# A change to a kernel

A Trainium2 kernel in raw Bass. Each change is traced through the code before it is run; then its result is given, and at the end why.

## The inputs

The reference program's inputs, by name, type and shape:

~~~text
L0_attn_x: float32 [4, 512, 256]
L0_attn_W_K: float32 [16, 128, 256]
L0_attn_W_Q: float32 [16, 128, 256]
L0_attn_W_V: float32 [16, 128, 256]
L0_attn_W_O: float32 [256, 2048]
L0_ffn_down_w: float32 [256, 128]
L0_ffn_down_b: float32 [128]
L0_ffn_up_w: float32 [128, 256]
L0_ffn_up_b: float32 [256]
L0_ffn_router_w: float32 [256, 8]
L0_ffn_router_b: float32 [8]
L0_ffn_shared_w1: float32 [128, 128]
L0_ffn_shared_b1: float32 [128]
L0_ffn_shared_w2: float32 [128, 128]
L0_ffn_shared_b2: float32 [128]
L0_ffn_core_w: float32 [256, 256]
L0_ffn_core_b: float32 [256]
L0_ffn_e0_w1: float32 [128, 128]
L0_ffn_e0_b1: float32 [128]
L0_ffn_e0_w2: float32 [128, 128]
L0_ffn_e0_b2: float32 [128]
L0_ffn_e1_w1: float32 [128, 256]
L0_ffn_e1_b1: float32 [256]
L0_ffn_e1_w2: float32 [256, 128]
L0_ffn_e1_b2: float32 [128]
L0_ffn_e2_w1: float32 [128, 384]
L0_ffn_e2_b1: float32 [384]
L0_ffn_e2_w2: float32 [384, 128]
L0_ffn_e2_b2: float32 [128]
L0_ffn_e3_w1: float32 [128, 512]
L0_ffn_e3_b1: float32 [512]
L0_ffn_e3_w2: float32 [512, 128]
L0_ffn_e3_b2: float32 [128]
L0_ffn_e4_w1: float32 [128, 128]
L0_ffn_e4_b1: float32 [128]
L0_ffn_e4_w2: float32 [128, 128]
L0_ffn_e4_b2: float32 [128]
L0_ffn_e5_w1: float32 [128, 256]
L0_ffn_e5_b1: float32 [256]
L0_ffn_e5_w2: float32 [256, 128]
L0_ffn_e5_b2: float32 [128]
L0_ffn_e6_w1: float32 [128, 384]
L0_ffn_e6_b1: float32 [384]
L0_ffn_e6_w2: float32 [384, 128]
L0_ffn_e6_b2: float32 [128]
L0_ffn_e7_w1: float32 [128, 512]
L0_ffn_e7_b1: float32 [512]
L0_ffn_e7_w2: float32 [512, 128]
L0_ffn_e7_b2: float32 [128]
L0_c: float32 [4, 256]
L0_wmod: float32 [256, 1536]
~~~

## The kernel

This version passes the check below. Parts that the changes do not touch are left out, as marked.

~~~python
from contextlib import ExitStack
import concourse.bass as bass
from concourse import mybir
F32 = mybir.dt.float32
F32R = mybir.dt.float32r
U32 = mybir.dt.uint32
ALU = mybir.AluOpType
ACT = mybir.ActivationFunctionType
AX = mybir.AxisListType
B, S, D, H, DH = 4, 512, 256, 16, 128
NU = B * H
NG = 4
HID = [128, 256, 384, 512, 128, 256, 384, 512]
NC = sum(HID) // 128
EXPERT = [e for e, h in enumerate(HID) for _ in range(h // 128)]
LAG = 3
EULER = 2.718281828459045
WARM = 56, 4, 24
INV = 1.0 / float(DH) ** 0.5
BIG = 3.0e38
F_W1, F_DOWN, F_CORE, F_SH1, F_SH2, F_UP, F_RT = 0, 2560, 2816, 3328, 3456, 3584, 3840
F_END = 3856
W2_END = NC * 128
C_ID, C_MASK, C_EXM, C_IOTA, C_COST, C_RB, C_ONE, C_END = 0, 128, 640, 800, 808, 816, 824, 832
B_DOWN, B_SH1, B_B1, B_SH2, B_END = 0, 1, 2, 22, 23
P_OFF = [0, 128, 384, 768]
S_AT = [(1, 0), (2, 256), (1, 128), (0, 0)]
S_ORDER = [(1, [0, 2]), (0, [3]), (2, [1])]
T_OFF = [0, 512, 1024, 896]
T_AT = [0, 0, 0, 384]
T_COLS = {0: (0, 512), 1: (512, 1024), 2: (1024, 1280)}
T_ORDER = [(2, [2]), (1, [1, 3]), (0, [0])]
def unit(u):
    return u // 16, (u % 16) // 4, u % 4
def attention_plan():
    pre, post = {}, {}
    def put(where, i, *events):
        where.setdefault(i, []).extend(events)
    put(post, 0, ("mg",), ("ms",), ("d0",))
    for b in (1, 2, 3):
        put(post, 3 * b - 3, ("lnp", b))
        put(pre, 3 * b - 2, ("lnn", b))
        put(post, 3 * b - 2, ("h", b, 0))
        put(post, 3 * b - 2 + (b > 1), ("h", b, 1))
    for n in range(4, 16):
        put(pre, 16 * (n // 4 - 1) + 5 + 2 * (n % 4), ("wh", n))
    for n in range(16, 20):
        put(pre, 34 + n, ("wh", n))
    for b in range(3):
        put(post, 53 + 4 * b, ("x2", b))
        put(pre, 54 + 4 * b, ("x2n", b))
        put(post, 54 + 4 * b, ("h2", b, 0))
        put(post, 55 + 4 * b, ("h2", b, 1))
    for b in range(2):
        put(post, 56 + 4 * b, ("r", b), *[("rp", b, c) for c in range(4)])
        put(post, 57 + 4 * b, ("ra", b))
        put(post, 58 + 4 * b, ("rb", b))
        put(post, 59 + 4 * b, ("wt", b))
    put(pre, 62, ("wh", 20), ("wh", 21))
    plan = [("b1",), ("mod0",), ("lnp", 0), ("wh", 0), ("wh", 1), ("lnn", 0), ("mod",),
            ("h", 0, 0), ("h", 0, 1), ("wh", 2), ("q", 0), ("k", 0), ("S", 0), ("q", 1), ("k", 1), ("norm", 0), ("wh", 3),
            ("v", 0, 0), ("v", 0, 1), ("T", 0)]
    for i in range(NU):
        if i + 1 < NU:
            plan.append(("S", i + 1))
        if i + 2 < NU:
            plan += [("q", i + 2), ("k", i + 2)]
        if i + 1 < NU:
            plan.append(("norm", i + 1))
        if i >= 2:
            plan.append(("wo", i // 2 - 1, i % 2))
        plan += pre.get(i, [])
        plan.append(("z", i))
        if i + 2 < NU:
            plan.append(("v", i // 2 + 1, i % 2))
        if i + 1 < NU:
            plan.append(("T", i + 1))
        plan += post.get(i, [])
        if i + 2 == NU:
            plan.append(("dn", 0))
    return plan
def ffn_plan():
    last = NU // 2 - 1
    at = {(0, 1): [("wh", 22), ("wo", last, 0), ("wo", last, 1), ("wl", 0), ("wl", 1), ("wl", 2), ("wl", 3)],
          (0, 3): [("x2", 3)], (0, 5): [("x2n", 3)], (0, 6): [("h2", 3, 0)], (0, 7): [("h2", 3, 1)],
          (0, 9): [("hs", 0, 0)], (0, 11): [("gx", 0, 0), ("hs", 0, 1)], (0, 13): [("gx", 0, 1)],
          (0, 14): [("r", 2)], (0, 15): [("dn", 1)], (0, 18): [("dta", 0)], (0, 19): [("dta", 1)],
          (0, 20): [("dta", 2), ("dt",)], (1, 6): [("D", 0)], (1, 12): [("wt", 2)], (1, 14): [("r", 3)],
          (2, 12): [("wt", 3)]}
    def put(t, j, *events):
        at.setdefault((t, j), []).extend(events)
    for t in range(2):
        for c in range(4):
            put(t, 16 + c, ("rp", t + 2, c))
        put(t + 1, 1, ("ra", t + 2))
        put(t + 1, 3, ("rb", t + 2))
    for t in range(1, B):
        put(t, 2, ("D", t), ("xb", t - 1))
        put(t, 6, ("o", t - 1))
        put(t, 8, ("up", t - 1, 0))
        put(t, 10, ("up", t - 1, 1))
        put(t, 11, ("hs", t, 0))
        put(t, 13, ("gx", t, 0), ("hs", t, 1))
        put(t, 15, ("gx", t, 1))
        if t + 1 < B:
            put(t, 17, ("dn", t + 1))
    put(B - 1, 18, ("xb", B - 1))
    chunks = B * (NC + 1)
    plan = []
    for n in range(chunks + LAG):
        if n < chunks:
            plan.append(("w1", n))
        if n >= LAG:
            plan.append(("w2", n - LAG))
        plan += at.get(divmod(n, NC + 1), [])
        if n >= LAG and EXP_OF(n - LAG) != EXP_OF(n - LAG + 1):
            t, e = EXP_OF(n - LAG)
            plan.append(("acc", t, e))
            if e and 8 * t + e + 3 < 8 * B:
                plan.append(("wl", 8 * t + e + 3))
    plan += [("o", B - 1), ("up", B - 1, 0), ("up", B - 1, 1)]
    return plan
def EXP_OF(n):
    t, j = divmod(n, NC + 1)
    return t, (0 if j == 0 else 1 + EXPERT[j - 1])
MISC = {"h": True, "q": True, "k": True, "v": True, "z": True, "wo": False, "h2": True, "r": False,
        "dn": True, "up": False, "wt": False, "D": False, "mg": False, "ms": False, "dt": False}
OWN = [("acc", B - 1, 8)]
def build(nc, x, ct, wmod, wat, wfa, wfb, cst, bcol, b2, ub, cb, out, scr, scw):
    plan = attention_plan() + ffn_plan()
    use, rd = {}, {}
    for ev in plan:
        if ev[0] in MISC:
# ... lines 134 to 143 left out
    wo_before = {}
    for ev in plan:
        if ev[0] in ("h", "h2"):
            wo_before[ev] = sum(1 for w in plan[:plan.index(ev)] if w[0] == "wo")
    with ExitStack() as ctx:
        def sb(name, cols, dt=F32, parts=128):
            return ctx.enter_context(nc.sbuf_tensor(name, [parts, cols], dt))
        def sem(name):
            return ctx.enter_context(nc.semaphore(name))
        hh, hl = sb("hh", 4096, F32R), sb("hl", 4096, F32R)
        W = [sb("W0", 8192, F32R), sb("W1", 8192, F32R)]
        X = sb("X", 4096)
        tmp = sb("tmp", 1024)
        fb = sb("fb", 1024)
        stage = sb("stage", 2048)
        cc = sb("cc", C_END)
# ... lines 160 to 163 left out
        modt = sb("modt", 32)
        sil = sb("sil", 24)
        mv = sb("mv", 8 + 24)
        rs = sb("rs", 16)
        sm = sb("sm", 4)
        nb = sb("nb", 4)
        ri = sb("ri", 4)
        wg = sb("wg", 128)
        rt = sb("rt", 256)
        ebase = sb("ebase", 32)
        ru = sb("ru", 32, U32)
# ... lines 175 to 178 left out
        with ExitStack() as att:
            def sa(name, cols, dt=F32):
                return att.enter_context(nc.sbuf_tensor(name, [128, cols], dt))
# ... lines 182 to 185 left out
            PB = sa("PB", 1280)
# ... lines 187 to 194 left out
        PS = [ctx.enter_context(nc.psum_tensor(f"S{n}", [128, 512], F32)) for n in range(3)]
        PT = [ctx.enter_context(nc.psum_tensor(f"T{n}", [128, 512], F32)) for n in range(2)] + [PS[2]]
        M = [ctx.enter_context(nc.psum_tensor(f"M{n}", [128, 512], F32)) for n in range(3)]
        ident = cc[:, C_ID:C_ID + 128]
        mask = cc[:, C_MASK:C_MASK + 512]
        s_x = [sem(f"s_x{b}") for b in range(B)]
# ... lines 201 to 204 left out
        mf, mh, me = sem("mf"), sem("mh"), sem("me")
        s_S, s_M, s_E, s_N, s_T = (sem(n) for n in ("s_S", "s_M", "s_E", "s_N", "s_T"))
        s_ph, s_pl = sem("s_ph"), sem("s_pl")
        s_v, s_a, s_mh = sem("s_v"), sem("s_a"), sem("s_mh")
        s_ve, s_r0, s_xn = sem("s_ve"), sem("s_r0"), sem("s_xn")
        s_lg, s_le, s_wg = sem("s_lg"), sem("s_le"), sem("s_wg")
        s_f1, s_gh, s_gl, s_o, s_ac = (sem(n) for n in ("s_f1", "s_gh", "s_gl", "s_o", "s_ac"))
        s_y, s_hs, s_xg, s_xl = (sem(n) for n in ("s_y", "s_hs", "s_xg", "s_xl"))
# ... lines 213 to 216 left out
        s_pa, s_oc = sem("s_pa"), sem("s_oc")
        s_ws = [sem(f"s_ws{t}") for t in range(B)]
        s_wb = [sem(f"s_wb{n}") for n in range(4)]
        s_fin, s_out = sem("s_fin"), sem("s_out")
        def bank(ev):
            return M[use[ev] % 3]
        def hT(b, k):
            s = slice(b * 1024 + k * 512, b * 1024 + k * 512 + 512)
            return hh[:, s], hl[:, s]
        def hTc(b, k, c):
            s = slice(b * 1024 + k * 512 + c * 128, b * 1024 + k * 512 + c * 128 + 128)
            return hh[:, s], hl[:, s]
        def wt(slot, at, n):
            return W[slot][:, at:at + n], W[slot][:, 4096 + at:4096 + at + n]
        def zs(h):
            return zt[:, h * 1024:h * 1024 + 512], zt[:, h * 1024 + 512:h * 1024 + 1024]
        def u_at(t):
            o = (t % 2) * 1024
            return ur[:, o:o + 512], ur[:, o + 512:o + 1024]
        def gx_at(t, k):
            o = (t % 2) * 1024 + k * 512
            return gxh[:, o:o + 512], gxl[:, o:o + 512]
        def u32(t):
            return stage[:, 512:1024] if t else u0[:]
        def acc_at(t):
            return stage[:, 1024 + (t % 2) * 512:1536 + (t % 2) * 512]
        def Gs(n):
            o = (n % 4) * 1024
            return Gr[:, o:o + 512], Gr[:, o + 512:o + 1024]
        def wb_at(i):
            o = (i % 2) * 512
            return (gab if i % 4 < 2 else tmp)[:, o:o + 512]
        def wT(t):
            return rows[0:8, 128 + (t % 2) * 512:640 + (t % 2) * 512]
        def xn_at(ev):
            return stage[:, 0:1024] if ev[:2] in (("h2", 3), ("x2n", 3)) else tmp[:]
        def lane(pair, a, n):
            return pair[0][:, a:a + n], pair[1][:, a:a + n]
        def piece(n):
            if n < 16:
                return wat[n // 4][:, (n % 4) * 1024:(n % 4) * 1024 + 1024], (n // 4) % 2, (n % 4) * 1024, 1024
            if n < 20:
                a = (n - 16) * 1024
                w = min(1024, F_END - a)
                return wfa[:, a:a + w], 0, a, w
            a = (n - 20) * 1024
            w = min(1024, W2_END - a)
            return wfb[:, a:a + w], 1, a, w
        def piece_after(n):
            if n < 8:
                return None
            if n < 20:
                return ("wo", 8 * (n // 4) - 9, 1)
            return ("v", NU // 2 - 1, 1)
        block = ctx.enter_context(nc.Block())
        @block.sync
        def _(sp):
            def load(n):
                src, _, _, w = piece(n)
                sp.dma_start(stage[:, (n % 2) * 1024:(n % 2) * 1024 + w], src).then_inc(s_st[n % 2], 16)
            def load_x(b):
                sp.dma_start(X[:, b * 1024:b * 1024 + 1024], x[:, b * 1024:b * 1024 + 1024]).then_inc(s_x[b], 16)
            load_x(0)
            load(0)
            sp.dma_start(cc[:, 0:128], cst[:, 0:128]).then_inc(s_id, 16)
            load(1)
            sp.dma_start(cc[:, 128:], cst[:, 128:]).then_inc(s_c, 16)
            sp.dma_start(X[:, 2048:4096], wmod[:, 1024:3072]).then_inc(s_wm2, 16)
            load_x(1)
            for ev in plan:
                if ev[0] == "ms":
                    sp.wait_ge(mf, use[ev] + 1)
                    load_x(2)
                    load_x(3)
                elif ev[0] == "wh":
                    n = ev[1]
                    if n + 2 < 23:
                        sp.wait_ge(s_wl, n) if n else sp.wait_ge(s_wd, 1)
                        load(n + 2)
                elif ev[0] == "wt":
                    t = ev[1]
                    sp.wait_ge(me, use[ev] + 1)
                    sp.dma_start(scw[8 * t:8 * t + 8, :], wT(t)).then_inc(s_ws[t], 16)
                elif ev[0] == "wl":
                    i = ev[1]
                    sp.wait_ge(s_ws[i // 8], 16)
                    if i < 2:
                        sp.wait_ge(me, use[("wo", NU // 2 - 1, 1)] + 1)
                    elif i < 4:
                        sp.wait_ge(mf, use[("h2", 2, 1)] + 1)
                    else:
                        sp.wait_ge(s_ac, acc_no[divmod(i - 4, 8)[0], (i - 4) % 8 + 1] + 1)
                    sp.dma_start(wb_at(i), scw[i:i + 1, :].broadcast_to([128, 512])).then_inc(s_wb[i % 4], 16)
                elif ev[0] == "up" and (ev[2] == 1 or ev[1] == B - 1):
                    _, t, c = ev
                    sp.wait_ge(s_fin, 2 * t + c + 1)
                    s = slice(t * 1024 + 512 * c * (t == B - 1), t * 1024 + 512 * (c + 1))
                    sp.dma_start(out[:, s], X[:, s]).then_inc(s_out, 16)
            sp.wait_ge(s_out, 16 * (B + 1))
        @block.gpsimd
        def _(pool):
# ... lines 318 to 324 left out
            for ev in plan:
                if ev[0] in ("lnp", "x2"):
                    if ln_no == 0:
                        pool.wait_ge(s_mh, 2)
                    pool.wait_ge(s_ve, ln_no + 1)
                    pool.tensor_tensor(rs[:, 4:8], rs[:, 0:4], rs[:, 12:16], ALU.pow).then_inc(s_r0, 1)
                    ln_no += 1
                if ev[0] == "mg":
# ... lines 333 to 338 left out
                if ev[0] == "acc" and ev[2] > 0 and ev not in OWN:
                    _, t, e = ev
                    i = 8 * t + e - 1
                    pool.wait_ge(s_ac, acc_no[(t, e)] + 1)
                    pool.wait_ge(s_pa, i) if i else None
                    pool.tensor_tensor(acc_at(t), acc_at(t), prod[:, (i % 2) * 512:(i % 2) * 512 + 512],
                                       ALU.add).then_inc(s_pa, 1)
                if ev[0] in ("rp", "ra"):
                    pool.wait_ge(s_lg, 2 * ev[1] + (1 if ev[0] == "rp" else 2))
                    if ev[0] == "rp":
                        w, dst, src = 8, rt[:, 64 + 8 * ev[2]:72 + 8 * ev[2]], rt[:, 32 + 8 * ev[2]:40 + 8 * ev[2]]
                    else:
                        w, dst, src = 4, rt[:, 168:172], rt[:, 160:164]
                    pool.tensor_tensor(dst, ebase[:, 0:w], src, ALU.pow).then_inc(s_le, 1)
                if ev[0] == "wh" and ev[1] >= 1:
                    n = ev[1]
# ... lines 355 to 367 left out
                if ev[0] == "hs":
# ... lines 369 to 372 left out
                    pool.wait_ge(s_xg, 2 * t + k)
                    pool.tensor_tensor(stage[:, 0:512], a.bitcast(F32), l.bitcast(F32), ALU.add).then_inc(s_hs, 1)
                if ev[0] == "xb":
                    t = ev[1]
# ... lines 377 to 379 left out
                    pool.wait_ge(s_xn, B + t + 1)
                    pool.wait_ge(s_g, 16)
                    pool.tensor_tensor(gob[:], oub[:], g, ALU.mult).then_inc(s_xb, 1)
                    pool.wait_ge(s_xb, 2 * t + 1)
                    y = X[:, t * 1024:t * 1024 + 1024].rearrange("p (a n) -> p a n", a=4)
                    gg = gob[:].rearrange("p (a n) -> p a n", a=1)
                    pool.tensor_tensor(y, y, gg.broadcast_to([128, 4, 256]), ALU.add).then_inc(s_xb, 1)
                if ev[0] == "up" and ev[1] < B - 1:
                    _, t, c = ev
                    y = X[:, t * 1024 + c * 512:t * 1024 + c * 512 + 512]
                    pool.wait_ge(s_xb, 2 * t + 2)
                    pool.wait_ge(me, use[ev] + 1)
                    pool.tensor_tensor(y, y, fb[:, c * 512:c * 512 + 512], ALU.add).then_inc(s_fin, 1)
        @block.scalar
        def _(act):
            act.dma_start(sil[:, 0:8], ct).then_inc(s_ct, 16)
            act.dma_start(PB[:, 0:1024], wmod[:, 0:1024]).then_inc(s_wm, 16)
            def exps(u, ns):
                for n in ns:
                    bk, chunks = S_ORDER[n]
                    act.wait_ge(s_M, 3 * u + n + 1)
                    if u > 0 and n == 0:
                        act.wait_ge(s_N, u)
                    for i in chunks:
                        w = 128 * (i + 1)
                        a = S_AT[i][1]
                        ins = act.activation(PB[:, P_OFF[i]:P_OFF[i] + w], PS[bk][:, a:a + w], ACT.Exp,
                                             bias=nb[:, i:i + 1], scale=-1.0, accum_out=sm[:, i:i + 1])
                    ins.then_inc(s_E, 1)
            for ev in plan:
# ... lines 410 to 416 left out
                elif kind == "wh":
# ... lines 418 to 420 left out
                    if piece_after(n):
                        act.wait_ge(mf, use[piece_after(n)] + 1)
                    act.copy(wt(slot, a, w)[0], stage[:, (n % 2) * 1024:(n % 2) * 1024 + w]).then_inc(s_wh, 1)
                elif kind in ("h", "h2"):
                    _, b, k = ev
# ... lines 426 to 429 left out
                    act.activation(hT(b, k)[0], bank(ev)[:], ACT.Identity,
                                   bias=modt[:, o + 4 * k + b:o + 4 * k + b + 1],
                                   scale=modt[:, o + 8 + 4 * k + b:o + 9 + 4 * k + b]).then_inc(mh, 1)
# ... lines 433 to 487 left out
        def _(pe):
            def mm3(o, lhs, rhs, start, stop, **kw):
                pe.matmul(o, lhs[0], rhs[0], start=start, stop=False, **kw)
                pe.matmul(o, lhs[0], rhs[1], start=False, stop=False, **kw)
                return pe.matmul(o, lhs[1], rhs[0], start=False, stop=stop, **kw)
            pe.wait_ge(s_z, 1)
            def warm(n):
                for _ in range(n):
                    pe.matmul(PT[0][:, 0:128], Dz[:], Dz[:], start=True, stop=True)
            warm(WARM[0])
            ln_no = 0
            for ev in plan:
# ... lines 500 to 530 left out
                elif kind in ("h", "h2"):
                    _, b, k = ev
                    if k == 0:
                        pe.wait_ge(s_xn, ln_no + 1)
# ... lines 535 to 578 left out
                elif kind == "T":
                    u = ev[1]
                    pe.wait_ge(s_N, u + 1)
                    for n, (bk, chunks) in enumerate(T_ORDER):
# ... lines 583 to 640 left out
                elif kind == "w2":
                    n = ev[1]
                    t, j = divmod(n, NC + 1)
                    X_ = acc_no[EXP_OF(n)]
# ... lines 645 to 674 left out
                elif kind == "wt":
                    t = ev[1]
                    pe.wait_ge(s_wg, t + 1)
# ... lines 678 to 700 left out
        def _(v):
            chain = [0]
            s_l = ctx.enter_context(nc.semaphore("s_l"))
            def link(ins):
                chain[0] += 1
                ins.then_inc(s_l, 1)
                v.wait_ge(s_l, chain[0])
            def bcast(ap, shape):
                return ap.broadcast_to(shape)
            def per(ap):
                return bcast(ap.rearrange("p (a n) -> p a n", n=1), [128, 4, 8])
            def stats(src, parts=4):
                for c in range(parts):
                    ins = v.bn_stats(mv[:, 8 + 6 * c:14 + 6 * c], src[:, 256 * c:256 * c + 256])
                link(ins)
                for c in range(parts):
                    ins = v.bn_aggr(mv[:, 2 * c:2 * c + 2], mv[:, 8 + 6 * c:14 + 6 * c])
                link(ins)
                v.tensor_scalar(rs[:, 0:4], mv[:, 1:8:2], 1e-5, None, ALU.add).then_inc(s_ve, 1)
            def normal(n, src, dst, parts=4):
                v.wait_ge(s_r0, n + 1)
                for c in range(parts):
                    ins = v.tensor_scalar(dst[:, 256 * c:256 * c + 256], src[:, 256 * c:256 * c + 256],
                                          mv[:, 2 * c:2 * c + 1], rs[:, 4 + c:5 + c], ALU.subtract, ALU.mult)
                ins.then_inc(s_xn, 1)
            def silu():
                v.wait_ge(s_ct, 16)
                v.wait_ge(s_sil, 1)
                link(v.tensor_scalar(sil[:, 16:24], sil[:, 8:16], 1.0, None, ALU.add))
                link(v.reciprocal(sil[:, 16:24], sil[:, 16:24]))
                v.tensor_tensor(sil[:, 16:24], sil[:, 16:24], sil[:, 0:8], ALU.mult).then_inc(s_sil, 1)
            ln_no = 0
            r_no = 0
# ... lines 734 to 736 left out
            for ev in plan:
# ... lines 738 to 769 left out
                elif kind in ("lnp", "x2"):
                    b = ev[1]
                    if kind == "lnp":
                        v.wait_ge(s_x[b], 16)
                    else:
                        v.wait_ge(s_y, 2 * (25 + 2 * b) + 2)
                    if ln_no:
                        v.wait_ge(s_xn, ln_no)
                    stats(X[:, b * 1024:b * 1024 + 1024])
                    if kind == "lnp" and b == 0:
                        silu()
                elif kind in ("lnn", "x2n"):
                    b = ev[1]
                    if ln_no == 7:
                        v.wait_ge(s_wl, 22)
                    elif ln_no:
                        v.wait_ge(mf, tmp_read[ln_no - 1])
                    normal(ln_no, X[:, b * 1024:b * 1024 + 1024], xn_at(ev))
                    ln_no += 1
                elif kind in ("h", "h2"):
                    _, b, k = ev
                    o = 0 if kind == "h" else 16
                    hi, lo = hT(b, k)
                    v.wait_ge(mh, rd[ev] + 1)
                    fbuf = fb[:, 512 * k:512 * k + 512]
                    v.wait_ge(s_y, wo_before[ev])
                    if fb_held[k]:
                        v.wait_ge(me, fb_held[k])
                    fb_held[k] = use[ev] + 1
                    link(v.tensor_scalar(fbuf, bank(ev)[:], modt[:, o + 8 + 4 * k + b:o + 9 + 4 * k + b],
                                         modt[:, o + 4 * k + b:o + 4 * k + b + 1], ALU.mult, ALU.add))
                    v.tensor_tensor(lo, fbuf, hi.bitcast(F32), ALU.subtract).then_inc(me, 1)
                elif kind in ("q", "k", "v", "z"):
                    v.wait_ge(mh, rd[ev] + 1)
                    if kind == "q":
                        hi, lo = qk[:, 0:512], qk[:, 512:1024]
# ... lines 806 to 828 left out
                elif kind == "norm":
                    u = ev[1]
                    v.wait_ge(s_E, 3 * u + 3)
                    link(v.reciprocal(ri[:], sm[:]))
                    for i in (1, 0, 2, 3):
# ... lines 834 to 843 left out
                elif kind == "wo":
# ... lines 845 to 855 left out
                    v.tensor_tensor(fb[:, c2 * 512:c2 * 512 + 512].rearrange("p (a n) -> p a n", a=2),
                                    bank(ev)[:].rearrange("p (a n) -> p a n", a=2), bcast(ga, [128, 2, 256]),
                                    ALU.mult).then_inc(me, 1)
                elif kind == "r":
                    b = ev[1]
                    v.wait_ge(mf, use[ev] + 1)
                    L = rt[:, 0:32]
                    L3 = L.rearrange("p (a n) -> p a n", a=4)
                    rb = cc[:, C_RB:C_RB + 8].rearrange("p (a n) -> p a n", a=1)
                    co = cc[:, C_COST:C_COST + 8].rearrange("p (a n) -> p a n", a=1)
                    v.tensor_tensor(L3, bank(ev)[:, 0:32].rearrange("p (a n) -> p a n", a=4),
                                    bcast(rb, [128, 4, 8]), ALU.add).then_inc(me, 1)
                    v.wait_ge(me, use[ev] + 1)
                    link(v.tensor_tensor(L3, L3, bcast(co, [128, 4, 8]), ALU.subtract))
                    mx = rt[:, 96:100]
                    link(v.tensor_reduce(mx, L3, AX.X, ALU.max))
                    e0 = rt[:, 32:64]
                    v.tensor_tensor(e0.rearrange("p (a n) -> p a n", a=4), L3, per(mx), ALU.subtract)\
                     .then_inc(s_lg, 1)
                elif kind == "ra":
                    v.wait_ge(s_le, 5 * r_no + 4)
                    mx = rt[:, 96:100]
                    pr = rt[:, 64:96]
                    pr3 = pr.rearrange("p (a n) -> p a n", a=4)
                    link(v.tensor_reduce(mx, pr3, AX.X, ALU.add))
                    link(v.reciprocal(mx, mx))
                    link(v.tensor_tensor(pr3, pr3, per(mx), ALU.mult))
                    for c in range(4):
                        ins = v.max(rt[:, 128 + 8 * c:136 + 8 * c], pr[:, 8 * c:8 * c + 8])
                    link(ins)
                    for c in range(4):
                        ins = v.max_index(ru[:, 8 * c:8 * c + 8], rt[:, 128 + 8 * c:136 + 8 * c],
                                          pr[:, 8 * c:8 * c + 8])
                    link(ins)
                    idx = rt[:, 0:32]
                    link(v.tensor_copy(idx, ru[:]))
                    v.tensor_tensor(rt[:, 160:164], rt[:, 129:160:8], rt[:, 128:160:8], ALU.subtract)\
                     .then_inc(s_lg, 1)
                elif kind == "rb":
                    b = ev[1]
                    v.wait_ge(s_le, 5 * r_no + 5)
                    idx = rt[:, 0:32]
                    io = cc[:, C_IOTA:C_IOTA + 8].rearrange("p (a n) -> p a n", a=1)
                    ee, ga_, gb_ = rt[:, 168:172], rt[:, 172:176], rt[:, 176:180]
                    link(v.tensor_scalar(ga_, ee, 1.0, None, ALU.add))
                    link(v.reciprocal(ga_, ga_))
                    link(v.tensor_tensor(gb_, ga_, ee, ALU.mult))
                    a3 = rt[:, 32:64].rearrange("p (a n) -> p a n", a=4)
                    b3 = rt[:, 64:96].rearrange("p (a n) -> p a n", a=4)
                    io4 = bcast(io, [128, 4, 8])
                    v.tensor_tensor(a3, io4, per(idx[:, 0:32:8]), ALU.is_equal)
                    link(v.tensor_tensor(b3, io4, per(idx[:, 1:32:8]), ALU.is_equal))
                    v.tensor_tensor(a3, a3, per(ga_), ALU.mult)
                    link(v.tensor_tensor(b3, b3, per(gb_), ALU.mult))
                    v.tensor_tensor(wg[:, 32 * b:32 * b + 32].rearrange("p (a n) -> p a n", a=4), a3, b3, ALU.add)\
                     .then_inc(s_wg, 1)
                    v.wait_ge(s_wg, r_no + 1)
                    r_no += 1
# ... lines 914 to 1021 left out
def kernel(**inputs):
# ... lines 1023 to 1025 left out
    A = {k: np.asarray(v) for k, v in inputs.items()}
    f = "L0_ffn_"
    def rowsplit(w):
        k = w.shape[0] // 128
        return w.reshape(k, 128, -1).transpose(1, 0, 2).reshape(128, -1)
    def perhead(w):
        return w.reshape(4, 4, 128, 2, 128).transpose(0, 4, 3, 1, 2).reshape(4, 128, 1024)
    wo = A["L0_attn_W_O"].reshape(256, 4, 4, 128).transpose(1, 3, 2, 0).reshape(4, 128, 1024)
# ... lines 1034 to 1038 left out
    b1 = np.concatenate([A[f"{f}e{e}_b1"].reshape(-1, 128).T for e in range(8)], 1)
# ... lines 1040 to 1053 left out
    ins = {
        "x": rowsplit(A["L0_attn_x"].reshape(2048, 256)),
        "ct": rowsplit(np.ascontiguousarray(A["L0_c"].T)),
        "wmod": np.concatenate([rowsplit(wm[:, 0:512]), rowsplit(wm[:, 512:])], 1),
        "wat": wat, "wfa": wfa, "wfb": wfb, "cst": cst, "bcol": bcol, "b2": b2,
        "ub": A[f + "up_b"][None], "cb": A[f + "core_b"][None],
# ... lines 1060 to 1062 left out
    for name, a in ins.items():
        arrays["in_" + name] = np.ascontiguousarray(a)
        aps[name] = nc.dram_tensor("in_" + name, a.shape, F32, kind="ExternalInput").ap()
    out = nc.dram_tensor("out_0", (128, 4096), F32, kind="ExternalOutput").ap()
    scr = nc.dram_tensor("scr", (2, 4, 256), F32, kind="Internal").ap()
    scw = nc.dram_tensor("scw", (8 * B, 512), F32, kind="Internal").ap()
# ... lines 1069 to 1073 left out
~~~

## The check

Each version is built for the chip and then run in the instruction-level simulator with its race detector on. The run must end, and the outputs must be finite and agree with the reference within bounds. A version can fail by a data race, a semaphore race, a deadlock, NaN or inf, wrong values, a read of memory that it has not written, or a refusal by the build. The simulator fills memory that was never written with NaN and refuses most reads of bytes that still belong to an earlier tile.

## Change 1, to the kernel above

~~~diff
--- before.py
+++ after.py
@@ -34,12 +34,13 @@
     return u // 16, (u % 16) // 4, u % 4
 def attention_plan():
     pre, post = {}, {}
+    fill = {}
     def put(where, i, *events):
         where.setdefault(i, []).extend(events)
     put(post, 0, ("mg",), ("ms",), ("d0",))
     for b in (1, 2, 3):
-        put(post, 3 * b - 3, ("lnp", b))
-        put(pre, 3 * b - 2, ("lnn", b))
+        put(fill, 3 * b - 3, *[("st", b, k) for k in range(4)])
+        put(fill, 3 * b - 2, ("nm", b, 0), ("nm", b, 1))
         put(post, 3 * b - 2, ("h", b, 0))
         put(post, 3 * b - 2 + (b > 1), ("h", b, 1))
     for n in range(4, 16):
@@ -47,53 +48,85 @@
     for n in range(16, 20):
         put(pre, 34 + n, ("wh", n))
     for b in range(3):
-        put(post, 53 + 4 * b, ("x2", b))
-        put(pre, 54 + 4 * b, ("x2n", b))
-        put(post, 54 + 4 * b, ("h2", b, 0))
-        put(post, 55 + 4 * b, ("h2", b, 1))
+        put(fill, 54 + 4 * b, *[("st", B + b, k) for k in range(4)])
+        put(fill, 55 + 4 * b, ("nm", B + b, 0), ("nm", B + b, 1))
+        put(post, 55 + 4 * b, ("h2", b, 0))
+        if b < 2:
+            put(post, 56 + 4 * b, ("h2", b, 1))
     for b in range(2):
-        put(post, 56 + 4 * b, ("r", b), *[("rp", b, c) for c in range(4)])
-        put(post, 57 + 4 * b, ("ra", b))
-        put(post, 58 + 4 * b, ("rb", b))
-        put(post, 59 + 4 * b, ("wt", b))
+        put(post, 57 + 4 * b, ("r", b))
+        put(fill, 58 + 4 * b, *[("rs", b, k) for k in (1, 2)])
+        put(post, 58 + 4 * b, *[("rp", b, c) for c in range(4)])
+        put(fill, 59 + 4 * b, *[("rs", b, k) for k in range(3, 10)])
+    put(fill, 60, *[("rs", 0, k) for k in range(10, 15)])
+    put(post, 60, ("wt", 0))
     put(pre, 62, ("wh", 20), ("wh", 21))
-    plan = [("b1",), ("mod0",), ("lnp", 0), ("wh", 0), ("wh", 1), ("lnn", 0), ("mod",),
+    plan = [("b1",), ("mod0",)] + [("st", 0, k) for k in range(4)] + [("silu",), ("wh", 0), ("wh", 1),
+            ("nm", 0, 0), ("nm", 0, 1), ("mod",),
             ("h", 0, 0), ("h", 0, 1), ("wh", 2), ("q", 0), ("k", 0), ("S", 0), ("q", 1), ("k", 1), ("norm", 0), ("wh", 3),
             ("v", 0, 0), ("v", 0, 1), ("T", 0)]
     for i in range(NU):
+        steps = fill.get(i, [])
+        def add(*events):
+            for ev in events:
+                plan.append(ev)
+                if steps and ev[0] not in ("S", "q"):
+                    plan.append(steps.pop(0))
         if i + 1 < NU:
-            plan.append(("S", i + 1))
+            add(("S", i + 1))
         if i + 2 < NU:
-            plan += [("q", i + 2), ("k", i + 2)]
+            add(("q", i + 2), ("k", i + 2))
         if i + 1 < NU:
-            plan.append(("norm", i + 1))
+            add(("norm", i + 1))
         if i >= 2:
-            plan.append(("wo", i // 2 - 1, i % 2))
-        plan += pre.get(i, [])
-        plan.append(("z", i))
+            add(("wo", i // 2 - 1, i % 2))
+        add(*pre.get(i, []))
+        add(("z", i))
         if i + 2 < NU:
-            plan.append(("v", i // 2 + 1, i % 2))
+            add(("v", i // 2 + 1, i % 2))
         if i + 1 < NU:
-            plan.append(("T", i + 1))
+            add(("T", i + 1))
+        plan += steps
         plan += post.get(i, [])
         if i + 2 == NU:
             plan.append(("dn", 0))
     return plan
 def ffn_plan():
     last = NU // 2 - 1
-    at = {(0, 1): [("wh", 22), ("wo", last, 0), ("wo", last, 1), ("wl", 0), ("wl", 1), ("wl", 2), ("wl", 3)],
-          (0, 3): [("x2", 3)], (0, 5): [("x2n", 3)], (0, 6): [("h2", 3, 0)], (0, 7): [("h2", 3, 1)],
-          (0, 9): [("hs", 0, 0)], (0, 11): [("gx", 0, 0), ("hs", 0, 1)], (0, 13): [("gx", 0, 1)],
-          (0, 14): [("r", 2)], (0, 15): [("dn", 1)], (0, 18): [("dta", 0)], (0, 19): [("dta", 1)],
-          (0, 20): [("dta", 2), ("dt",)], (1, 6): [("D", 0)], (1, 12): [("wt", 2)], (1, 14): [("r", 3)],
-          (2, 12): [("wt", 3)]}
+    at = {}
     def put(t, j, *events):
         at.setdefault((t, j), []).extend(events)
+    put(0, 1, ("wh", 22), ("wo", last, 0), ("wo", last, 1), ("wl", 0), ("wl", 1))
+    put(0, 2, ("h2", 2, 1), ("wl", 2), ("wl", 3))
+    for k, j in enumerate((3, 4, 5, 6)):
+        put(0, j, ("st", 7, k))
+    put(0, 7, ("nm", 7, 0))
+    put(0, 8, ("nm", 7, 1))
+    put(0, 9, ("h2", 3, 0))
+    put(0, 10, ("h2", 3, 1))
+    put(0, 11, ("hs", 0, 0))
+    put(0, 13, ("gx", 0, 0), ("hs", 0, 1))
+    put(0, 15, ("gx", 0, 1))
+    put(0, 16, ("dn", 1))
+    for c in range(3):
+        put(0, 18 + c, ("dta", c))
+    put(0, 20, ("dt",))
+    put(1, 6, ("D", 0))
+    put(1, 12, ("wt", 2))
+    put(2, 12, ("wt", 3))
+    for k in range(10, 15):
+        put(0, k - 10, ("rs", 1, k))
+    put(0, 5, ("wt", 1))
     for t in range(2):
+        put(t, 7, ("r", t + 2))
+        for k in (1, 2):
+            put(t, 7 + k, ("rs", t + 2, k))
         for c in range(4):
-            put(t, 16 + c, ("rp", t + 2, c))
-        put(t + 1, 1, ("ra", t + 2))
-        put(t + 1, 3, ("rb", t + 2))
+            put(t, 11 + c, ("rp", t + 2, c))
+        for k in range(3, 10):
+            put(t, 13 + k - (k > 7), ("rs", t + 2, k))
+        for k in range(10, 15):
+            put(t + 1, k - 9, ("rs", t + 2, k))
     for t in range(1, B):
         put(t, 2, ("D", t), ("xb", t - 1))
         put(t, 6, ("o", t - 1))
@@ -207,13 +240,14 @@
         s_ph, s_pl = sem("s_ph"), sem("s_pl")
         s_v, s_a, s_mh = sem("s_v"), sem("s_a"), sem("s_mh")
         s_ve, s_r0, s_xn = sem("s_ve"), sem("s_r0"), sem("s_xn")
-        s_lg, s_le, s_wg = sem("s_lg"), sem("s_le"), sem("s_wg")
+        s_le = sem("s_le")
         s_f1, s_gh, s_gl, s_o, s_ac = (sem(n) for n in ("s_f1", "s_gh", "s_gl", "s_o", "s_ac"))
         s_y, s_hs, s_xg, s_xl = (sem(n) for n in ("s_y", "s_hs", "s_xg", "s_xl"))
         s_g0, s_gz, s_dt, s_dc = (sem(n) for n in ("s_g0", "s_gz", "s_dt", "s_dc"))
         s_z = sem("s_z")
         s_xb = sem("s_xb")
         s_id = sem("s_id")
+        s_ri, s_P3, s_rt, s_st_ = sem("s_ri"), sem("s_P3"), sem("s_rt"), sem("s_st_")
         s_pa, s_oc = sem("s_pa"), sem("s_oc")
         s_ws = [sem(f"s_ws{t}") for t in range(B)]
         s_wb = [sem(f"s_wb{n}") for n in range(4)]
@@ -249,7 +283,7 @@
         def wT(t):
             return rows[0:8, 128 + (t % 2) * 512:640 + (t % 2) * 512]
         def xn_at(ev):
-            return stage[:, 0:1024] if ev[:2] in (("h2", 3), ("x2n", 3)) else tmp[:]
+            return stage[:, 0:1024] if ev[:2] == ("h2", 3) else tmp[:]
         def lane(pair, a, n):
             return pair[0][:, a:a + n], pair[1][:, a:a + n]
         def piece(n):
@@ -323,7 +357,7 @@
             pool.dma_start(gab[:, 0:256], cb.broadcast_to([128, 256])).then_inc(s_b, 16)
             ln_no = 0
             for ev in plan:
-                if ev[0] in ("lnp", "x2"):
+                if ev[0] == "st" and ev[2] == 3:
                     if ln_no == 0:
                         pool.wait_ge(s_mh, 2)
                     pool.wait_ge(s_ve, ln_no + 1)
@@ -343,8 +377,8 @@
                     pool.wait_ge(s_pa, i) if i else None
                     pool.tensor_tensor(acc_at(t), acc_at(t), prod[:, (i % 2) * 512:(i % 2) * 512 + 512],
                                        ALU.add).then_inc(s_pa, 1)
-                if ev[0] in ("rp", "ra"):
-                    pool.wait_ge(s_lg, 2 * ev[1] + (1 if ev[0] == "rp" else 2))
+                if ev[0] == "rp" or (ev[0] == "rs" and ev[2] == 9):
+                    pool.wait_ge(s_rt, 15 * ev[1] + (3 if ev[0] == "rp" else 10))
                     if ev[0] == "rp":
                         w, dst, src = 8, rt[:, 64 + 8 * ev[2]:72 + 8 * ev[2]], rt[:, 32 + 8 * ev[2]:40 + 8 * ev[2]]
                     else:
@@ -377,7 +411,7 @@
                     g = gab[:, 1024 + t * 256:1280 + t * 256]
                     if t:
                         pool.wait_ge(s_xb, 2 * t)
-                    pool.wait_ge(s_xn, B + t + 1)
+                    pool.wait_ge(s_xn, 2 * (B + t) + 2)
                     pool.wait_ge(s_g, 16)
                     pool.tensor_tensor(gob[:], oub[:], g, ALU.mult).then_inc(s_xb, 1)
                     pool.wait_ge(s_xb, 2 * t + 1)
@@ -394,6 +428,7 @@
         def _(act):
             act.dma_start(sil[:, 0:8], ct).then_inc(s_ct, 16)
             act.dma_start(PB[:, 0:1024], wmod[:, 0:1024]).then_inc(s_wm, 16)
+            fb_held = [0, 0]
             def exps(u, ns):
                 for n in ns:
                     bk, chunks = S_ORDER[n]
@@ -427,9 +462,20 @@
                     act.wait_ge(mf, use[ev] + 1)
                     if use[ev] == 0:
                         act.wait_ge(s_mc, 1)
-                    act.activation(hT(b, k)[0], bank(ev)[:], ACT.Identity,
-                                   bias=modt[:, o + 4 * k + b:o + 4 * k + b + 1],
-                                   scale=modt[:, o + 8 + 4 * k + b:o + 9 + 4 * k + b]).then_inc(mh, 1)
+                    act.wait_ge(s_y, wo_before[ev])
+                    if fb_held[k]:
+                        act.wait_ge(me, fb_held[k])
+                    fb_held[k] = use[ev] + 1
+                    bias = modt[:, o + 4 * k + b:o + 4 * k + b + 1]
+                    scale = modt[:, o + 8 + 4 * k + b:o + 9 + 4 * k + b]
+                    act.activation(fb[:, 512 * k:512 * k + 512], bank(ev)[:], ACT.Identity, bias=bias,
+                                   scale=scale).then_inc(s_v, 1)
+                    act.activation(hT(b, k)[0], bank(ev)[:], ACT.Identity, bias=bias, scale=scale).then_inc(mh, 1)
+                elif kind == "norm":
+                    u = ev[1]
+                    act.wait_ge(s_ri, u + 1)
+                    p = PB[:, P_OFF[3]:P_OFF[3] + 512]
+                    act.activation(p, p, ACT.Copy, scale=ri[:, 3:4]).then_inc(s_P3, 1)
                 elif kind in ("q", "k", "v", "z"):
                     act.wait_ge(mf, use[ev] + 1)
                     if kind == "q":
@@ -531,7 +577,7 @@
                 elif kind in ("h", "h2"):
                     _, b, k = ev
                     if k == 0:
-                        pe.wait_ge(s_xn, ln_no + 1)
+                        pe.wait_ge(s_xn, 2 * ln_no + 2)
                         ln_no += 1
                     if m == 0:
                         pe.wait_ge(s_id, 16)
@@ -579,6 +625,7 @@
                 elif kind == "T":
                     u = ev[1]
                     pe.wait_ge(s_N, u + 1)
+                    pe.wait_ge(s_P3, u + 1)
                     for n, (bk, chunks) in enumerate(T_ORDER):
                         if u > 0:
                             pe.wait_ge(s_pl, 3 * u - 3 + n + 1)
@@ -674,7 +721,7 @@
                               start=False, stop=True).then_inc(mf, 1)
                 elif kind == "wt":
                     t = ev[1]
-                    pe.wait_ge(s_wg, t + 1)
+                    pe.wait_ge(s_rt, 15 * t + 15)
                     for c in range(4):
                         ins = pe.matmul(o[0:8, 128 * c:128 * c + 128], wg[:, 32 * t + 8 * c:32 * t + 8 * c + 8],
                                         ident, start=True, stop=True)
@@ -709,28 +756,65 @@
                 return ap.broadcast_to(shape)
             def per(ap):
                 return bcast(ap.rearrange("p (a n) -> p a n", n=1), [128, 4, 8])
-            def stats(src, parts=4):
-                for c in range(parts):
-                    ins = v.bn_stats(mv[:, 8 + 6 * c:14 + 6 * c], src[:, 256 * c:256 * c + 256])
-                link(ins)
-                for c in range(parts):
-                    ins = v.bn_aggr(mv[:, 2 * c:2 * c + 2], mv[:, 8 + 6 * c:14 + 6 * c])
-                link(ins)
-                v.tensor_scalar(rs[:, 0:4], mv[:, 1:8:2], 1e-5, None, ALU.add).then_inc(s_ve, 1)
-            def normal(n, src, dst, parts=4):
-                v.wait_ge(s_r0, n + 1)
-                for c in range(parts):
-                    ins = v.tensor_scalar(dst[:, 256 * c:256 * c + 256], src[:, 256 * c:256 * c + 256],
-                                          mv[:, 2 * c:2 * c + 1], rs[:, 4 + c:5 + c], ALU.subtract, ALU.mult)
-                ins.then_inc(s_xn, 1)
+            def router(ev, b, k):
+                L, e0, pr = rt[:, 0:32], rt[:, 32:64], rt[:, 64:96]
+                L3, e3, pr3 = (a.rearrange("p (a n) -> p a n", a=4) for a in (L, e0, pr))
+                mx = rt[:, 96:100]
+                ee, ga_, gb_ = rt[:, 168:172], rt[:, 172:176], rt[:, 176:180]
+                rb, co, io = (cc[:, a:a + 8].rearrange("p (a n) -> p a n", a=1) for a in (C_RB, C_COST, C_IOTA))
+                io4 = bcast(io, [128, 4, 8])
+                top = [rt[:, 128 + 8 * c:136 + 8 * c] for c in range(4)]
+                if k == 0:
+                    v.wait_ge(mf, use[ev] + 1)
+                    if b:
+                        v.wait_ge(s_rt, 15 * b)
+                    ins = v.tensor_tensor(L3, bank(ev)[:, 0:32].rearrange("p (a n) -> p a n", a=4),
+                                          bcast(rb, [128, 4, 8]), ALU.add)
+                    ins.then_inc(me, 1)
+                    v.wait_ge(me, use[ev] + 1)
+                    return v.tensor_tensor(L3, L3, bcast(co, [128, 4, 8]), ALU.subtract)
+                if k == 1:
+                    return v.tensor_reduce(mx, L3, AX.X, ALU.max)
+                if k == 2:
+                    return v.tensor_tensor(e3, L3, per(mx), ALU.subtract)
+                if k == 3:
+                    v.wait_ge(s_le, 5 * b + 4)
+                    return v.tensor_reduce(mx, pr3, AX.X, ALU.add)
+                if k == 4:
+                    return v.reciprocal(mx, mx)
+                if k == 5:
+                    return v.tensor_tensor(pr3, pr3, per(mx), ALU.mult)
+                if k == 6:
+                    for c in range(4):
+                        ins = v.max(top[c], pr[:, 8 * c:8 * c + 8])
+                    return ins
+                if k == 7:
+                    for c in range(4):
+                        ins = v.max_index(ru[:, 8 * c:8 * c + 8], top[c], pr[:, 8 * c:8 * c + 8])
+                    return ins
+                if k == 8:
+                    return v.tensor_copy(L, ru[:])
+                if k == 9:
+                    return v.tensor_tensor(rt[:, 160:164], rt[:, 129:160:8], rt[:, 128:160:8], ALU.subtract)
+                if k == 10:
+                    v.wait_ge(s_le, 5 * b + 5)
+                    return v.tensor_scalar(ga_, ee, 1.0, None, ALU.add)
+                if k == 11:
+                    return v.reciprocal(ga_, ga_)
+                if k == 12:
+                    v.tensor_tensor(e3, io4, per(L[:, 0:32:8]), ALU.is_equal)
+                    v.tensor_tensor(pr3, io4, per(L[:, 1:32:8]), ALU.is_equal)
+                    return v.tensor_tensor(gb_, ga_, ee, ALU.mult)
+                if k == 13:
+                    v.tensor_tensor(e3, e3, per(ga_), ALU.mult)
+                    return v.tensor_tensor(pr3, pr3, per(gb_), ALU.mult)
+                return v.tensor_tensor(wg[:, 32 * b:32 * b + 32].rearrange("p (a n) -> p a n", a=4), e3, pr3, ALU.add)
             def silu():
                 v.wait_ge(s_ct, 16)
                 v.wait_ge(s_sil, 1)
                 link(v.tensor_scalar(sil[:, 16:24], sil[:, 8:16], 1.0, None, ALU.add))
                 link(v.reciprocal(sil[:, 16:24], sil[:, 16:24]))
                 v.tensor_tensor(sil[:, 16:24], sil[:, 16:24], sil[:, 0:8], ALU.mult).then_inc(s_sil, 1)
-            ln_no = 0
-            r_no = 0
             tmp_read = [use[("h", b, 1)] + 1 for b in range(B)] + [use[("h2", b, 1)] + 1 for b in range(B)]
             fb_held = [0, 0]
             xv = 0
@@ -767,38 +851,52 @@
                     v.wait_ge(s_wh, n + 1)
                     v.tensor_tensor(lo, stage[:, n * 1024:n * 1024 + w], hi.bitcast(F32), ALU.subtract)\
                      .then_inc(s_wd, 1)
-                elif kind in ("lnp", "x2"):
-                    b = ev[1]
-                    if kind == "lnp":
-                        v.wait_ge(s_x[b], 16)
+                elif kind == "silu":
+                    silu()
+                elif kind == "st":
+                    _, n, k = ev
+                    b = n % B
+                    if k == 0:
+                        if n < B:
+                            v.wait_ge(s_x[b], 16)
+                        else:
+                            v.wait_ge(s_y, 2 * (25 + 2 * b) + 2)
+                        if n:
+                            v.wait_ge(s_xn, 2 * n)
+                    if k < 2:
+                        for c in (2 * k, 2 * k + 1):
+                            ins = v.bn_stats(mv[:, 8 + 6 * c:14 + 6 * c], X[:, b * 1024 + 256 * c:b * 1024 + 256 * c + 256])
+                        ins.then_inc(s_st_, 1)
+                    elif k == 2:
+                        v.wait_ge(s_st_, 3 * n + 2)
+                        for c in range(4):
+                            ins = v.bn_aggr(mv[:, 2 * c:2 * c + 2], mv[:, 8 + 6 * c:14 + 6 * c])
+                        ins.then_inc(s_st_, 1)
                     else:
-                        v.wait_ge(s_y, 2 * (25 + 2 * b) + 2)
-                    if ln_no:
-                        v.wait_ge(s_xn, ln_no)
-                    stats(X[:, b * 1024:b * 1024 + 1024])
-                    if kind == "lnp" and b == 0:
-                        silu()
-                elif kind in ("lnn", "x2n"):
-                    b = ev[1]
-                    if ln_no == 7:
+                        v.wait_ge(s_st_, 3 * n + 3)
+                        v.tensor_scalar(rs[:, 0:4], mv[:, 1:8:2], 1e-5, None, ALU.add).then_inc(s_ve, 1)
+                elif kind == "nm":
+                    _, n, k = ev
+                    b = n % B
+                    dst = stage[:, 0:1024] if n == 7 else tmp[:]
+                    if n == 7:
                         v.wait_ge(s_wl, 22)
-                    elif ln_no:
-                        v.wait_ge(mf, tmp_read[ln_no - 1])
-                    normal(ln_no, X[:, b * 1024:b * 1024 + 1024], xn_at(ev))
-                    ln_no += 1
+                    elif n:
+                        v.wait_ge(mf, tmp_read[n - 1])
+                    v.wait_ge(s_r0, n + 1)
+                    for c in (2 * k, 2 * k + 1):
+                        ins = v.tensor_scalar(dst[:, 256 * c:256 * c + 256],
+                                              X[:, b * 1024 + 256 * c:b * 1024 + 256 * c + 256],
+                                              mv[:, 2 * c:2 * c + 1], rs[:, 4 + c:5 + c], ALU.subtract, ALU.mult)
+                    ins.then_inc(s_xn, 1)
                 elif kind in ("h", "h2"):
                     _, b, k = ev
-                    o = 0 if kind == "h" else 16
                     hi, lo = hT(b, k)
+                    xv += 1
                     v.wait_ge(mh, rd[ev] + 1)
-                    fbuf = fb[:, 512 * k:512 * k + 512]
-                    v.wait_ge(s_y, wo_before[ev])
-                    if fb_held[k]:
-                        v.wait_ge(me, fb_held[k])
+                    v.wait_ge(s_v, xv)
                     fb_held[k] = use[ev] + 1
-                    link(v.tensor_scalar(fbuf, bank(ev)[:], modt[:, o + 8 + 4 * k + b:o + 9 + 4 * k + b],
-                                         modt[:, o + 4 * k + b:o + 4 * k + b + 1], ALU.mult, ALU.add))
-                    v.tensor_tensor(lo, fbuf, hi.bitcast(F32), ALU.subtract).then_inc(me, 1)
+                    v.tensor_tensor(lo, fb[:, 512 * k:512 * k + 512], hi.bitcast(F32), ALU.subtract).then_inc(me, 1)
                 elif kind in ("q", "k", "v", "z"):
                     v.wait_ge(mh, rd[ev] + 1)
                     if kind == "q":
@@ -829,8 +927,11 @@
                 elif kind == "norm":
                     u = ev[1]
                     v.wait_ge(s_E, 3 * u + 3)
-                    link(v.reciprocal(ri[:], sm[:]))
-                    for i in (1, 0, 2, 3):
+                    if u:
+                        v.wait_ge(s_P3, u)
+                    v.reciprocal(ri[:], sm[:]).then_inc(s_ri, 1)
+                    v.wait_ge(s_ri, u + 1)
+                    for i in (1, 0, 2):
                         p = PB[:, P_OFF[i]:P_OFF[i] + 128 * (i + 1)]
                         ins = v.tensor_scalar(p, p, ri[:, i:i + 1], None, ALU.mult)
                     ins.then_inc(s_N, 1)
@@ -856,61 +957,11 @@
                     v.tensor_tensor(fb[:, c2 * 512:c2 * 512 + 512].rearrange("p (a n) -> p a n", a=2),
                                     bank(ev)[:].rearrange("p (a n) -> p a n", a=2), bcast(ga, [128, 2, 256]),
                                     ALU.mult).then_inc(me, 1)
-                elif kind == "r":
-                    b = ev[1]
-                    v.wait_ge(mf, use[ev] + 1)
-                    L = rt[:, 0:32]
-                    L3 = L.rearrange("p (a n) -> p a n", a=4)
-                    rb = cc[:, C_RB:C_RB + 8].rearrange("p (a n) -> p a n", a=1)
-                    co = cc[:, C_COST:C_COST + 8].rearrange("p (a n) -> p a n", a=1)
-                    v.tensor_tensor(L3, bank(ev)[:, 0:32].rearrange("p (a n) -> p a n", a=4),
-                                    bcast(rb, [128, 4, 8]), ALU.add).then_inc(me, 1)
-                    v.wait_ge(me, use[ev] + 1)
-                    link(v.tensor_tensor(L3, L3, bcast(co, [128, 4, 8]), ALU.subtract))
-                    mx = rt[:, 96:100]
-                    link(v.tensor_reduce(mx, L3, AX.X, ALU.max))
-                    e0 = rt[:, 32:64]
-                    v.tensor_tensor(e0.rearrange("p (a n) -> p a n", a=4), L3, per(mx), ALU.subtract)\
-                     .then_inc(s_lg, 1)
-                elif kind == "ra":
-                    v.wait_ge(s_le, 5 * r_no + 4)
-                    mx = rt[:, 96:100]
-                    pr = rt[:, 64:96]
-                    pr3 = pr.rearrange("p (a n) -> p a n", a=4)
-                    link(v.tensor_reduce(mx, pr3, AX.X, ALU.add))
-                    link(v.reciprocal(mx, mx))
-                    link(v.tensor_tensor(pr3, pr3, per(mx), ALU.mult))
-                    for c in range(4):
-                        ins = v.max(rt[:, 128 + 8 * c:136 + 8 * c], pr[:, 8 * c:8 * c + 8])
-                    link(ins)
-                    for c in range(4):
-                        ins = v.max_index(ru[:, 8 * c:8 * c + 8], rt[:, 128 + 8 * c:136 + 8 * c],
-                                          pr[:, 8 * c:8 * c + 8])
-                    link(ins)
-                    idx = rt[:, 0:32]
-                    link(v.tensor_copy(idx, ru[:]))
-                    v.tensor_tensor(rt[:, 160:164], rt[:, 129:160:8], rt[:, 128:160:8], ALU.subtract)\
-                     .then_inc(s_lg, 1)
-                elif kind == "rb":
-                    b = ev[1]
-                    v.wait_ge(s_le, 5 * r_no + 5)
-                    idx = rt[:, 0:32]
-                    io = cc[:, C_IOTA:C_IOTA + 8].rearrange("p (a n) -> p a n", a=1)
-                    ee, ga_, gb_ = rt[:, 168:172], rt[:, 172:176], rt[:, 176:180]
-                    link(v.tensor_scalar(ga_, ee, 1.0, None, ALU.add))
-                    link(v.reciprocal(ga_, ga_))
-                    link(v.tensor_tensor(gb_, ga_, ee, ALU.mult))
-                    a3 = rt[:, 32:64].rearrange("p (a n) -> p a n", a=4)
-                    b3 = rt[:, 64:96].rearrange("p (a n) -> p a n", a=4)
-                    io4 = bcast(io, [128, 4, 8])
-                    v.tensor_tensor(a3, io4, per(idx[:, 0:32:8]), ALU.is_equal)
-                    link(v.tensor_tensor(b3, io4, per(idx[:, 1:32:8]), ALU.is_equal))
-                    v.tensor_tensor(a3, a3, per(ga_), ALU.mult)
-                    link(v.tensor_tensor(b3, b3, per(gb_), ALU.mult))
-                    v.tensor_tensor(wg[:, 32 * b:32 * b + 32].rearrange("p (a n) -> p a n", a=4), a3, b3, ALU.add)\
-                     .then_inc(s_wg, 1)
-                    v.wait_ge(s_wg, r_no + 1)
-                    r_no += 1
+                elif kind in ("r", "rs"):
+                    b, k = ev[1], (0 if kind == "r" else ev[2])
+                    if k:
+                        v.wait_ge(s_rt, 15 * b + k)
+                    router(ev, b, k).then_inc(s_rt, 1)
                 elif kind == "d0":
                     v.wait_ge(s_g0, 1)
                     v.wait_ge(s_c, 16)
~~~

### Trace

1. Hunks in order.
   - `attention_plan`: `lnp`/`lnn`/`x2`/`x2n`/`ra`/`rb` become `st`, `nm` and `rs` steps, dealt out through `fill` and `add`.
   - `ffn_plan`: `at` is rebuilt, and the router of t+2 is spread over slots (t, j).
   - Semaphores: `s_lg` and `s_wg` go; `s_ri`, `s_P3`, `s_rt` and `s_st_` come.
   - Pool: pow triggers move to `st` k=3, `rp` and `rs` k=9; `xb` waits on `s_xn` at 2(B+t)+2.
   - ACT: `h`/`h2` write `fb` and increment `s_v`; `norm` scales P chunk 3 in `PB`.
   - PE: `s_xn` counts double, T also waits on `s_P3`, `wt` waits on `s_rt`.
   - Vector: `router` has 15 steps; stats and normalise are split; `h` loses its `fb` write; `norm` loses chunk 3.

2. Do the stats counts fit? Per n, `st` k=0, 1 and 2 each increment `s_st_`, giving 3n+1 to 3n+3. k=2 waits for 3n+2 and k=3 for 3n+3. Both match. For n=0 the pow needs `s_ve` 1; for n=7 it needs 8. `nm` n waits on `s_r0` n+1. Two `nm` halves make `s_xn` 2n+2, which PE awaits at `2 * ln_no + 2`. `st` n, k=0 waits on `s_xn` 2n before reusing `mv`, and `rs` is then free too, because `nm` follows `s_r0`. These counts agree.

3. Are steps lost in the attention loop? `steps.pop(0)` follows each added event other than S and q, and `plan += steps` flushes the remainder before `post`. At i=58 the list is `st` 5 k=0..3, then `rs` 0 k=1, 2; `post` 58 then places the four `rp`. At i=59 it is `nm` 5 twice, then `rs` 0 k=3..9. At i=60 it is k=10..14, and `wt` 0 comes after them. For i=63 only `wo`, z and the flush remain, carrying `nm` 6 and `rs` 1 k=3..9. All of these reach the plan.

4. Does X have its final value before the second stats? `st` 4 at i=54 waits on `s_y` at 2·25+2=52. `("wo", 25, 1)` was planned at i=53, where 53//2-1=25, and is number 52. For b=2, i=62 asks for 60, and `wo` (29,1) stands at i=61. Both are earlier in the plan.

5. Is the ACT write of `fb` ordered? It waits on `s_y` at `wo_before[ev]`, so Pool has consumed earlier `wo` products, and on `me` at the last `h` use of that half, so Vector has read it. Vector waits on `s_v` and `mh` before subtracting. Whether ACT is the only incrementer of `s_v`, and where else `xv` moves, lies in omitted lines.

6. P chunk 3: Vector waits on `s_E` 3u+3, writes `ri`, and increments `s_ri`. ACT waits on `s_ri` u+1, copies `PB[:, 768:1280]` in place and increments `s_P3`. T waits on `s_P3` u+1. The next `ri` write waits on `s_P3` u. A [128,1] scale and an SBUF operand are legal for ACT. Where ACT calls `exps` is omitted, so its place against `norm` cannot be settled here.

7. Router counts for b=0: `r` gives `s_rt` 1, k=1 gives 2, k=2 gives 3. `rp` waits for 3. The four pows give `s_le` 4, which k=3 awaits. k=9 gives 10, Pool's last pow waits for 10, and k=10 waits on `s_le` 5. k=14 gives 15, which PE's `wt` awaits. The scheme holds if every step appears in the plan.

8. b=1: `r` at post 61, k=1, 2 at i=62, `rp` at post 62, k=3..9 at i=63. k=10..14 go to `put(0, k - 10, ...)`, j=0..4, and `wt` 1 stands at (0,5). `s_rt` ends at 30.

9. b=2, t=0: does every slot exist? The loop emits `plan += at.get(divmod(n, NC + 1), [])`. `HID` sums to 2·(128+256+384+512)=2560, so NC=20, the divisor is 21, and j runs 0 to 20.
   - `r` at (0,7); k=1 at 8; k=2 at 9; `rp` at 11..14.
   - `put(t, 13 + k - (k > 7), ("rs", t + 2, k))`: k=3→16, 4→17, 5→18, 6→19, 7→20, 8→20, 9→21.
   - Key (0,21) is never produced by `divmod(n, 21)`; n=21 gives (1,0).
   
   Thus `("rs", 2, 9)` is silently absent. Could the trailing LAG trips emit it? With n up to 86 they give (4,0) to (4,2), so no.

10. Consequence for Vector: `s_rt` has 30 from b=0 and 1, and b=2 steps k=0..8 bring it to 39. The next b=2 step is k=10 at (1,1), whose guard is `v.wait_ge(s_rt, 15 * b + k)` = 40. Every printed increment of `s_rt` is the one after `router`, and it sits on the same Vector queue behind this wait. No other engine is shown incrementing `s_rt`. Vector stops for ever.

11. Does Pool offer a way out? Its last pow is tied to the same event, `ev[0] == "rs" and ev[2] == 9`, so it is never issued for b=2 either. Even past the first wait, k=10's `s_le` wait of 5·2+5=15 would see only 14. Both guards are unmeetable. The same slot error repeats for t=1, b=3.

12. Spread to the other engines: Vector's later `wt` evacuation and lo-splits never come, PE's `wt` 2 waits on `s_rt` 45, and SP's waits on `me` for `wt` 2 and at the end on `s_out` 16·5 cannot be met. The run cannot end.

13. Remaining places: `h2` 2 1 at (0,2) precedes `r` 2 at (0,7), and `nm` 7 at (0,7), (0,8) precedes `h2` 3 at (0,9), (0,10); these orders are sound. `wl` 2 and 3 load into `tmp` after waiting on `mf` of `("h2", 2, 1)`, which is now earlier in the same slot.

14. Weighing: the missing ninth step is certain on every schedule and rests wholly on printed lines. The unseen `s_v` incrementers and `exps` placement are only possibilities, though they would act earlier in the run. The forecast is a hang with Vector waiting for `s_rt` 40 at slot (1,1).

Verdict before the run: it deadlocks (chance of passing: 3 in 100).

### Result

The version deadlocked.

~~~text
DeadlockException: Deadlock detected!
simulate(): machine quiescent with 19 timeline(s) still parked — deadlock:
  Core 0: DVE waits for an instruction of its own.
  Core 0: DVE is stuck at I-12457 (EventSemaphore, just before kernel.py:801): s_rt (Sem156) is 39 and must be >= 40. DVE I-12458 (TensorScalarPtr, kernel.py:801) would add 1, but comes 1 instruction after this wait, on the same engine; 18 more instructions would add to it.
  Core 0: PE is stuck at I-9168 (Matmult, kernel.py:536): s_ac (Sem142) is 8 and must be >= 9. DVE I-12469 (TensorTensor, kernel.py:1020) would add 1, but com
~~~

## Trying a fix

Step 9 found it: `("rs", 2, 9)` goes to absent slot (0, 21). Hence DVE's `s_rt` is 39, and k=10 needs 40. The repair must plan k=9 before k=10; capping the slot at 20 also restores `("rs", 3, 9)`. PE's `s_ac` wait, cut after "but com", follows.

~~~diff
--- before.py
+++ after.py
@@ -125,5 +125,5 @@
             put(t, 11 + c, ("rp", t + 2, c))
         for k in range(3, 10):
-            put(t, 13 + k - (k > 7), ("rs", t + 2, k))
+            put(t, min(13 + k, 20), ("rs", t + 2, k))
         for k in range(10, 15):
             put(t + 1, k - 9, ("rs", t + 2, k))
~~~

Steps 3 to 6 keep slots 16 to 19, and 7, 8 and 9 follow in order at 20. Both `s_rt` and Pool's last pow then get their event, so b=2 ends at 45 and b=3 at 60. No buffer or semaphore is added. The remaining risk is a later race or count error in the moved events after slot (1, 1), which the hang hid; the printed counts make a pass more likely. Chance of passing: 77 in 100.

The patched version passed the check.

The run confirms that the hang is gone and that no hidden count or race error fails the check; the patched version was not run on a chip. The patch cures the fault: `min(13 + k, 20)` plans the missing step for both t and adds no wait. It gives up some of the spread, since steps 7, 8 and 9 share slot 20. Slot (t + 1, 0), just before k=10, would by the code also serve.

## Why change 1 failed

The rule that decides the case comes from the code: `at.get(divmod(n, NC + 1), [])` reads only the keys that `divmod` yields, so an event under any other key never reaches the plan. Before the change the top-two difference was the last instruction of the single event `ra`, placed at (t + 1, 1), a key that is read, so it could not be lost on its own.

The emitted program itself holds an unsatisfiable wait, which the Trainium skill's page on debugging hangs names as a cause of hangs, so a chip would hang too (not run).

The trace in hindsight. Steps 9 and 10 decided it, and the run of the patched version bears them out.

Recounts agree: `wo` (25, 1) is number 52, `s_rt` ends at 30 after b = 1, and n up to 86 gives at most (4, 2). The same dropped slot for t = 1 follows from the code, though the failing run stopped before it.

Step 12 is right that the run cannot end, but PE does not park where it says. `s_rt` stays at 39, so PE could not pass the wait for 45 at `wt` 2. The message has PE at the wait for `s_ac` 9 instead, so it stopped before `wt` 2.

Steps 5 and 6 left the `s_v` incrementers and the place of `exps` to omitted lines; the patched version keeps those lines and passes, so they cause no failure in the check.

To carry over. When events are placed by computed keys into a table that is read only over a fixed range, evaluate the key for every loop index, the last included: a key out of range drops the event without an error, and a counter that assumes every step then stalls.
